# A change to a kernel

A Trainium2 kernel in raw Bass for eight cores. Each change is traced through the code before it is run; then its result is given, and at the end why.

## The inputs

From the reference program:

~~~python
kernel_name = 'mk_xattn_seq_d2_seqx_r8_3f70e7'
~~~

The reference program's inputs, by name, type and shape, before any split over the cores:

~~~text
x: float32 [32, 64, 256]
ctx_1024: float32 [32, 64, 128]
pos_1xS: int32 [1, 64]
mask_BxS_ik0: int32 [32, 64]
L0_xattn_W_mem: float32 [256, 128]
L0_xattn_W_gate: float32 [256, 512]
L0_xattn_b_gate: float32 [256]
L0_xattn_norm_w: float32 [256]
L1_xattn_ln_in_w: float32 [256]
L1_xattn_ln_post_attn_w: float32 [256]
L1_xattn_ln_post_cross_w: float32 [256]
L1_xattn_v_qkv: float32 [256, 768]
L1_xattn_l_qkv: float32 [256, 768]
L1_xattn_v_dense: float32 [256, 256]
L1_xattn_l_dense: float32 [256, 256]
L1_xattn_cq_w: float32 [256, 128]
L1_xattn_ckv_w: float32 [128, 256]
L1_xattn_cdense_w: float32 [128, 256]
L1_xattn_v_gate: float32 [256, 688]
L1_xattn_v_up: float32 [256, 688]
L1_xattn_v_down: float32 [688, 256]
L1_xattn_l_gate: float32 [256, 688]
L1_xattn_l_up: float32 [256, 688]
L1_xattn_l_down: float32 [688, 256]
~~~

## The kernel

This version passes the check below. Parts that the changes do not touch are left out, as marked.

~~~python
from contextlib import ExitStack
import concourse.bass as bass
from concourse import mybir
F32 = mybir.dt.float32
F32R = mybir.dt.float32r
I32 = mybir.dt.int32
ALU = mybir.AluOpType
ACT = mybir.ActivationFunctionType
AX_X = mybir.AxisListType.X
P = 128
B, S, D, C = 32, 64, 256, 128
CORES = 8
TOK = B * S // CORES
NT = TOK // P
KD = D // P
E = 2
HEADS = 16
HD, CHD = D // HEADS, C // HEADS
PAIRS = HEADS // 2
INNER = 688
FULL = INNER // P
LEFT = INNER - FULL * P
UP_LEFT = 64
UNITS = FULL + 1
EPS = 1e-6
MASKED = -1e30
VB, CVB = 2 * HD + 2, 2 * CHD + 2
GU = FULL * 2 * P + UP_LEFT + LEFT
QKV = 3 * D
STAGE = 8 * P
RING = 5
EPS_COL = D
AT_LN = P + S + 8
AT_TRIG = AT_LN + 3 * KD
AT_POS = AT_TRIG + 2 * HD
AT_MASK = AT_POS + S
FIXED = AT_MASK + 2 * NT
def build_program(nc, a, out):
    with ExitStack() as ctx:
        def sb(name, shape, dt=F32):
            return ctx.enter_context(nc.sbuf_tensor(name, shape, dt))
        def sem(name):
            return ctx.enter_context(nc.semaphore(name))
        def sems(name, n):
            return [sem(f"{name}{k}") for k in range(n)]
        qkv_hi, qkv_lo = sb("qkv_hi", [P, KD, E, QKV], F32R), sb("qkv_lo", [P, KD, E, QKV], F32R)
        gu_hi, gu_lo = sb("gu_hi", [P, KD * E * GU], F32R), sb("gu_lo", [P, KD * E * GU], F32R)
# ... lines 48 to 52 left out
        with (nc.sbuf_tensor("xw", [P, KD * C + KD * TOK], F32) as xw,
              nc.sbuf_tensor("cx", [P, TOK + 2 * C], F32) as cx,
              nc.sbuf_tensor("w_l0", [P, KD * D + 2 * D], F32) as w_l0,
              nc.sbuf_tensor("q0", [P, TOK], F32) as q0,
              nc.sbuf_tensor("p0", [P, 2, P], F32) as p0,
              nc.sbuf_tensor("am", [P, TOK], F32) as am,
              nc.sbuf_tensor("xn", [P, NT * D + D], F32) as xn):
            pass
        HB = 3
        hb = sb("hb", [P, HB, TOK])
        h_hi, h_lo = sb("h_hi", [P, UNITS, TOK], F32R), sb("h_lo", [P, UNITS, TOK], F32R)
        up_left = sb("up_left", [LEFT, TOK])
        t_hi, t_lo = sb("t_hi", [P, KD, E, TOK], F32R), sb("t_lo", [P, KD, E, TOK], F32R)
        f = sb("f", [P, NT, D + 1])
        res = sb("res", [P, NT, D + 1])
        sm = sb("sm", [P, NT, 2, 512])
        v_tok = sb("v_tok", [P, NT, D])
        q_t = sb("q_t", [P, NT, 2, P])
# ... lines 71 to 84 left out
        ident, causal, consts = fixed[:, 0:P], fixed[:, P:P + S], fixed[:, P + S:P + S + 8]
# ... lines 86 to 102 left out
        ps = ctx.enter_context(nc.psum_tensor("ps", [P, 8, 512], F32))
# ... lines 104 to 111 left out
        w_cdense, ln_mlp = w_late[:, at_cdense:at_cdense + D], w_late[:, at_cdense + D:]
        def SC(t, c):
            return 4 * t + c
        def G(t):
            return 4 * t + 2
        def H(t):
            return 4 * t + 3
        def unit_bank(n):
            return SC(n // 2 % NT, n % 2)
        SC0, P0T, GM, TRIG, Q0 = SC(0, 0), SC(0, 1), SC(1, 0), SC(1, 1), H(1)
        CK, CV = SC(0, 0), SC(0, 1)
        def tile(t):
            return slice(t * P, (t + 1) * P)
        def inner(n):
            return slice(0, P if n < FULL else LEFT)
        def gu_part(w, n, k=0, e=0, u=0):
            width = 2 * P if n < FULL else UP_LEFT + LEFT
            at = n * KD * E * 2 * P + (k * E + e) * width + u * P
            return w[:, at:at + min(P, width)]
        chunks = [(a["w_qkv"][k, e], P, QKV, qkv_hi[:, k, e], qkv_lo[:, k, e]) for k in range(KD) for e in range(E)]
        DENSE_CHUNK = len(chunks)
        chunks += [(a["w_dense"], P, KD * E * D, dense_hi[:, :, :].rearrange("p k n -> p (k n)"),
                    dense_lo[:, :, :].rearrange("p k n -> p (k n)"))]
        GU_CHUNK = len(chunks)
        for n in range(UNITS):
            cols = slice(n * KD * E * 2 * P, min((n + 1) * KD * E * 2 * P, KD * E * GU))
            chunks.append((a["w_gu"][:, cols], P, cols.stop - cols.start, gu_hi[:, cols], gu_lo[:, cols]))
        DOWN_CHUNK = len(chunks)
        dh, dl = (w[:, 0:FULL].rearrange("p n c -> p (n c)") for w in (down_hi, down_lo))
        for n in range(0, FULL, 2):
            cols = slice(n * E * D, min(n + 2, FULL) * E * D)
            chunks.append((a["w_down"][:, cols], P, cols.stop - cols.start, dh[:, cols], dl[:, cols]))
        chunks.append((a["w_down_left"], LEFT, E * D, down_hi[0:LEFT, FULL], down_lo[0:LEFT, FULL]))
        def turn(n):
            return n // RING + 1
        def down_chunk(n):
            return DOWN_CHUNK + (n // 2 if n < FULL else (FULL + 1) // 2)
        xw_in, cx_in, gxf_in, gate_m_in, b_in, xn_in, late_in = (
            sem(n) for n in "xw_in cx_in gxf_in gate_m_in b_in xn_in late_in".split())
        stored = sem("stored")
        raw_in, w_hi_r, w_lo_r = (sems(n, RING) for n in "raw_in w_hi_r w_lo_r".split())
        zeroed, filled, scale_r, cq_w_r = sem("zeroed"), sem("filled"), sem("scale_r"), sem("cq_w_r")
# ... lines 154 to 170 left out
        ctxt_mm, ctx_hi_r, ctx_lo_r, dense_mm, x2_v, x2_r = (
            sem(n) for n in "ctxt_mm ctx_hi_r ctx_lo_r dense_mm x2_v x2_r".split())
        x2t_mm, x2t_r, cq_mm, cq_r = sem("x2t_mm"), sem("x2t_r"), sem("cq_mm"), sem("cq_r")
        cctxt_mm, cctxt_r, cd_mm, x3_r = sem("cctxt_mm"), sem("cctxt_r"), sem("cd_mm"), sem("x3_r")
        mi_r, mi_hi_r, mi_lo_r, mit_hi_mm, mit_lo_mm, mit_hi_r, mit_lo_r = (
            sem(n) for n in "mi_r mi_hi_r mi_lo_r mit_hi_mm mit_lo_mm mit_hi_r mit_lo_r".split())
        gu_mm, th_r, tg_r, h_r, h_hi_r, h_lo_r, down_mm, y_v, y_r = (
            sem(n) for n in "gu_mm th_r tg_r h_r h_hi_r h_lo_r down_mm y_v y_r".split())
        def f32(ap):
            return ap.bitcast(F32)
        block = ctx.enter_context(nc.Block())
        @block.sync
        def _(sp):
            def load_chunk(n):
                src, rows, cols = chunks[n][:3]
                if n >= RING:
                    sp.wait_ge(w_lo_r[n % RING], turn(n - RING))
                sp.dma_start(stage[0:rows, n % RING, 0:cols], src).then_inc(raw_in[n % RING], 16)
            sp.dma_start(xw[:, :], a["xw"]).then_inc(xw_in, 16)
            sp.dma_start(cx[:, :], a["cx"]).then_inc(cx_in, 16)
            sp.dma_start(gxf[:, :], a["gxf"]).then_inc(gxf_in, 16)
            sp.dma_start(w_l0[:, 0:KD * D + D], a["w_gate_m"]).then_inc(gate_m_in, 16)
            sp.dma_start(b_row[:, :], a["b_gate"]).then_inc(b_in, 16)
            load_chunk(0)
            load_chunk(1)
            sp.dma_start(xn[:, :], a["xn"]).then_inc(xn_in, 16)
            load_chunk(2)
            load_chunk(3)
            sp.dma_start(w_late[:, :], a["w_late"]).then_inc(late_in, 16)
            for n in range(4, len(chunks)):
                load_chunk(n)
            for t in range(NT):
                sp.wait_ge(y_r, t + 1)
                sp.dma_start(out[t], y[:, t, :]).then_inc(stored, 16)
            sp.wait_ge(stored, 16 * NT)
        @block.scalar
        def _(act):
            def copy(out_, in_, scale=1.0):
                return act.activation(out_, in_, ACT.Copy, scale=scale)
            def split_chunk(n):
                _, rows, cols, hi, _ = chunks[n]
                act.wait_ge(raw_in[n % RING], 16 * turn(n))
                copy(hi, stage[0:rows, n % RING, 0:cols]).then_inc(w_hi_r[n % RING], 1)
            def squares(n, t):
                return (sm[:, t, 0, :], sm[:, t, 1, :], kblk[:, t].rearrange("p m e n -> p (m e n)"),
                        vblk[:, t].rearrange("p b h c -> p (b h c)"))[n]
            def mean_square(n, t, x, width):
                act.activation(squares(n, t)[:, 0:width], x[:, t, 0:width],
                               ACT.Square, scale=float(D) ** -0.5,
                               accum_out=mean_sq[:, n, t:t + 1]).then_inc(sq_r[n], 1)
            def ck_blocks():
                act.wait_ge(ck_mm, 1)
                for m in range(4):
                    last = copy(ckblk[:, m, :], ps[:, CK, 0:TOK], consts[:, 2 + m:3 + m])
                last.then_inc(ck_r, 1)
            def q0_out():
                act.wait_ge(q0_mm, 1)
                copy(q0[:, :], ps[:, Q0, 0:TOK], float(D) ** -0.5).then_inc(q0_r, 1)
            def exp0():
                act.wait_ge(low0_r, 1)
                act.activation(p0[:, 0, :], p0[:, 0, :], ACT.Exp).then_inc(exp0_r, 1)
            def gm_out():
                act.wait_ge(gm_mm, 1)
                copy(w_ctx[:, D:2 * D], ps[:, GM, 0:D]).then_inc(gm_r, 1)
            def p0_t_out():
                act.wait_ge(p0t_mm, 1)
                copy(p0[:, 1, :], ps[:, P0T, 0:P]).then_inc(p0t_r, 1)
            def am_out(t):
                act.wait_ge(am_mm, t + 1)
                copy(am[:, tile(t)], ps[:, H(t), 0:P]).then_inc(am_r, 1)
            def trig_out():
                act.wait_ge(trig_mm, 1)
                copy(trig[:, :, :], ps[:, TRIG, 0:2 * HD]).then_inc(trig_r, 1)
            def mask_tables():
                act.wait_ge(gxf_in, 16)
                copy(ident_r[:, :], ident)
                copy(causal_r[:, :], causal).then_inc(mask_set, 1)
            def diagonals(t):
                act.wait_ge(picks, 1)
                for e in range(E):
                    last = copy(diag[:, t, e, :], ident, pick[:, e, t:t + 1])
                last.then_inc(diag_r, 1)
            def gate(t):
                act.wait_ge(mcz_mm, t + 1)
                act.activation(f[:, t, 0:D], ps[:, G(t), D:2 * D], ACT.Tanh, scale=0.5).then_inc(tanh_r, 1)
            def squares_f(t):
                act.wait_ge(fused, t + 1)
                mean_square(0, t, f, D + 1)
            def squares_g(t):
                act.wait_ge(g_r, t + 1)
                mean_square(1, t, res, D)
            def split_ft(t):
                act.wait_ge(ft_mm, t + 1)
                act.wait_ge(scale_r, 1)
                for k in range(KD):
                    copy(t_hi[:, k, :, tile(t)], ps[:, H(t), k * E * P:(k + 1) * E * P].rearrange("p (e n) -> p e n", e=E),
                         qkv_scale[:, k:k + 1]).then_inc(ft_hi, 1)
            def trig_scale(t):
                act.wait_ge(rms_r[1], t + 1)
                if t == 0:
                    act.wait_ge(trig_r, 1)
                copy(trig_s[:, t], trig[:, :, :], rms[:, 1, t:t + 1]).then_inc(trigs_r, 1)
            def residual(t):
                act.wait_ge(rms_r[0], t + 1)
                copy(res[:, t, 0:D], res[:, t, 0:D], rms[:, 0, t:t + 1]).then_inc(x1_r, 1)
            def values_out(t):
                act.wait_ge(v_mm, t + 1)
                act.wait_ge(rms_r[1], t + 1)
                copy(v_tok[:, t, :], ps[:, H(t), 0:D], rms[:, 1, t:t + 1]).then_inc(v_r, 1)
            def fill_vblk(t):
                act.wait_ge(v_r, t + 1)
                v = v_tok[:, t, :].rearrange("p (h e c) -> p h e c", h=PAIRS, e=2)
                for b in range(2):
                    for e in range(2):
                        last = copy(vblk[64 * e:64 * e + 64, t, b, :, e * HD:(e + 1) * HD], v[64 * b:64 * b + 64, :, e, :])
                last.then_inc(vb_r, 1)
            def q_out(t):
                act.wait_ge(qt_mm, t + 1)
                copy(q_t[:, t, :, :], ps[:, G(t), 0:2 * P]).then_inc(qt_r, 1)
            def probs(t, k, c):
                act.wait_ge(low_r[k], 2 * t + c + 1)
                if k == 1:
                    act.wait_ge(rms_r[2], t + 1)
                x = sm[:, t, c, :]
                act.activation(x, x, ACT.Exp, scale=float(HD) ** -0.5 if k == 0 else rms[:, 2, t:t + 1]
                               ).then_inc(exp_r[k], 1)
            def probs_t_out(t, k, c):
                act.wait_ge(pt_mm[k], 2 * t + c + 1)
                copy(sm[:, t, c, :], ps[:, SC(t, c), :]).then_inc(pt_r[k], 1)
            def ctx_t_out(t):
                act.wait_ge(ctxt_mm, t + 1)
                copy(ctx_hi[:, t], ps[:, G(t), 0:D].rearrange("p (k n) -> p k n", k=KD)).then_inc(ctx_hi_r, 1)
            def squares_x2(t):
                act.wait_ge(x2_r, t + 1)
                mean_square(2, t, res, D + 1)
            def x2_t_out(t):
                act.wait_ge(x2t_mm, t + 1)
                copy(x2_t[:, t], ps[:, G(t), 0:D]).then_inc(x2t_r, 1)
            def cq_out(t):
                act.wait_ge(cq_mm, t + 1)
                copy(cq_t[:, t, :], ps[:, G(t), 2 * P:3 * P], float(CHD) ** -0.5).then_inc(cq_r, 1)
            def cctx_t_out(t):
                act.wait_ge(cctxt_mm, t + 1)
                copy(cctx_t[:, t, :], ps[:, G(t), 3 * P:4 * P]).then_inc(cctxt_r, 1)
            def squares_x3(t):
                act.wait_ge(cd_mm, t + 1)
                act.activation(squares(3, t)[:, 0:D + 1], ps[:, H(t), 0:D + 1], ACT.Square, scale=float(D) ** -0.5,
                               accum_out=mean_sq[:, 3, t:t + 1]).then_inc(sq_r[3], 1)
            def mi_high(t):
                act.wait_ge(mi_r, t + 1)
                act.wait_ge(rms_r[3], t + 1)
                copy(mi_hi[:, t, :], f[:, t, 0:D], rms[:, 3, t:t + 1]).then_inc(mi_hi_r, 1)
            def mi_high_out(t):
                act.wait_ge(mit_hi_mm, t + 1)
                copy(t_hi[:, :, :, tile(t)], ps[:, G(t), :].rearrange("p (k e n) -> p k e n", k=KD, e=E)
                     ).then_inc(mit_hi_r, 1)
            def tanh_unit(n):
                act.wait_ge(gu_mm, n + 1)
                if n >= HB:
                    act.wait_ge(h_lo_r, n + 1 - HB)
                r = inner(n)
                if n == FULL:
                    copy(up_left[:, :], ps[UP_LEFT:UP_LEFT + LEFT, unit_bank(n), 0:TOK])
                act.activation(hb[r, n % HB, :], ps[r, unit_bank(n), 0:TOK], ACT.Tanh, scale=0.5).then_inc(th_r, 1)
            def split_h(n):
                act.wait_ge(h_r, n + 1)
                r = inner(n)
                copy(h_hi[r, n, :], hb[r, n % HB, :]).then_inc(h_hi_r, 1)
            act.preload_act_table(ACT.Exp)
            q0_out()
            exp0()
            diagonals(0)
            diagonals(1)
            gm_out()
# ... lines 345 to 402 left out
            cctx_t_out(1)
            squares_x3(1)
            mi_high(1)
            mi_high_out(1)
            split_chunk(8)
            split_chunk(9)
            tanh_unit(0)
            split_chunk(10)
            tanh_unit(1)
            split_chunk(11)
            split_h(0)
            tanh_unit(2)
            split_chunk(12)
            split_h(1)
            tanh_unit(3)
            split_chunk(13)
            split_h(2)
            tanh_unit(4)
            split_chunk(14)
            split_h(3)
            tanh_unit(5)
            split_h(4)
            split_h(5)
        @block.vector
        def _(dve):
            def split_hi(n):
                _, rows, cols, hi, _ = chunks[n]
                dve.wait_ge(raw_in[n % RING], 16 * turn(n))
                dve.tensor_copy(hi, stage[0:rows, n % RING, 0:cols]).then_inc(w_hi_r[n % RING], 1)
            def split_lo(n):
                _, rows, cols, hi, lo = chunks[n]
                dve.wait_ge(w_hi_r[n % RING], turn(n))
                dve.tensor_tensor(lo, stage[0:rows, n % RING, 0:cols], f32(hi), ALU.subtract).then_inc(w_lo_r[n % RING], 1)
            def lo_part(out_, full, hi_part):
                return dve.tensor_tensor(out_, full, f32(hi_part), ALU.subtract)
            def weighted_sum(out_, in0, factor, in1):
                return dve.scalar_tensor_tensor(out=out_, in0=in0, scalar=factor, in1=in1, op0=ALU.mult, op1=ALU.add)
            def idle_zeros():
                dve.memset(f32(idle[:, :]), 0.0).then_inc(idle_set, 1)
            def fixed_columns():
                for x in (f, res):
                    dve.memset(x[:, :, EPS_COL:EPS_COL + 1], (EPS * D) ** 0.5)
                dve.memset(ones_row[:, :], 1.0).then_inc(zeroed, 1)
            def ones_in_blocks():
                dve.wait_ge(zeroed, 2)
                for e in range(2):
                    dve.memset(vblk[64 * e:64 * e + 64, :, :, :, 2 * HD + e:2 * HD + e + 1], 1.0)
                    last = dve.memset(cvblk[64 * e:64 * e + 64, :, :, :, 2 * CHD + e:2 * CHD + e + 1], 1.0)
                last.then_inc(filled, 1)
            def softmax0_and_picks():
# ... lines 453 to 457 left out
                dve.tensor_tensor(p, sc0, top0[:, :].unsqueeze(2).to_broadcast([P, NT, S]),
                                  ALU.subtract).then_inc(low0_r, 1)
                dve.wait_ge(gxf_in, 16)
                dve.tensor_scalar(mask_is1[:, :, :], mask_in, 1.0, None, ALU.is_equal).then_inc(is1, 1)
                dve.wait_ge(is1, 1)
                dve.scalar_tensor_tensor(out=pick[:, 0, :], in0=mask_is1[:, 0, :], scalar=consts[:, 6:7],
                                         in1=mask_is1[:, 1, :], op0=ALU.mult, op1=ALU.mult).then_inc(pick_v, 1)
                dve.wait_ge(exp0_r, 1)
                dve.tensor_reduce(sum0[:, 0, :], p, AX_X, ALU.add).then_inc(sum0_r, 1)
                dve.wait_ge(pick_v, 1)
                dve.tensor_scalar(pick[:, 1, :], pick[:, 0, :], -1.0, 1.0, ALU.mult, ALU.add).then_inc(picks, 1)
                dve.wait_ge(sum0_r, 1)
                dve.reciprocal(sum0[:, 1, :], sum0[:, 0, :]).then_inc(inv0_r, 1)
                dve.wait_ge(picks, 1)
                dve.tensor_scalar(pick_half[:, :, :], pick[:, :, :], 0.5, None, ALU.mult).then_inc(half_r, 1)
                dve.wait_ge(inv0_r, 1)
                dve.tensor_tensor(p, p, sum0[:, 1, :].unsqueeze(2).to_broadcast([P, NT, S]), ALU.mult).then_inc(p0_r, 1)
            def positions():
                dve.wait_ge(gxf_in, 16)
                dve.tensor_copy(pos_f[:, :], pos_i).then_inc(pos_done, 1)
                dve.wait_ge(pos_done, 1)
                dve.tensor_scalar(pos_neg[:, :], pos_f[:, :], 0.0, float(S), ALU.is_lt, ALU.mult).then_inc(pos_done, 1)
                dve.wait_ge(pos_done, 2)
                dve.tensor_tensor(pos_f[:, :], pos_f[:, :], pos_neg[:, :], ALU.add).then_inc(pos_done, 1)
                dve.wait_ge(pos_done, 3)
                dve.tensor_scalar(pos_f[:, :], pos_f[:, :], 0.0, float(S - 1), ALU.max, ALU.min).then_inc(pos_done, 1)
                dve.wait_ge(pos_done, 4)
                dve.tensor_scalar(onehot[:, :, :], pos_f[:, :].unsqueeze(1).to_broadcast([S, 2, S]),
                                  consts[0:S, 7:8], None, ALU.is_equal).then_inc(pos_done, 1)
            def fuse(t):
                x = f[:, t, 0:D]
                dve.wait_ge(tanh_r, t + 1)
                dve.scalar_tensor_tensor(out=x, in0=x, scalar=1.0, in1=ps[:, G(t), 0:D],
                                         op0=ALU.add, op1=ALU.mult).then_inc(gated, 1)
                dve.wait_ge(gated, t + 1)
                dve.wait_ge(xn_in, 16)
                weighted_sum(x, x, 0.5, x_tok[:, t, :]).then_inc(fused, 1)
            def weigh(t):
                dve.wait_ge(fused, t + 1)
                dve.wait_ge(xn_in, 16)
                dve.tensor_tensor(res[:, t, 0:D], f[:, t, 0:D], norm0, ALU.mult).then_inc(g_r, 1)
# ... lines 499 to 505 left out
            def rotary(t, part):
# ... lines 507 to 517 left out
                last.then_inc(rope_parts, 1)
                dve.wait_ge(rope_parts, 2 * t + (1 if part else 2))
                dve.tensor_tensor(ra, ra, rb, ALU.add).then_inc(k_rope if part else q_rope, 1)
            def k_out(t):
                dve.wait_ge(kt_mm, t + 1)
                k = ps[:, H(t), D:2 * D].rearrange("p (m n) -> p m n", m=2)
                dve.tensor_tensor(kblk[:, t], k.unsqueeze(2).to_broadcast([P, 2, 2, P]),
                                  consts[:, 0:2].unsqueeze(1).unsqueeze(3).to_broadcast([P, 2, 2, P]), ALU.mult).then_inc(kb_r, 1)
            def less_top(t, k, c):
                src = ps[:, SC(t, c), :].rearrange("p (g s) -> p g s", s=S)
# ... lines 528 to 532 left out
                dve.tensor_tensor(to, src, highest.unsqueeze(2).to_broadcast([P, 8, S]),
                                  ALU.subtract).then_inc(low_r[k], 1)
            def context(t, k):
                width, block_, to = ((HD, VB, ctx_n), (CHD, CVB, cctx_n))[k]
                dve.wait_ge(pv_mm[k], t + 1)
                pv = ps[:, H(t), 0:PAIRS * block_].rearrange("p (h c) -> p h c", c=block_)
                dve.reciprocal(inv[:, t, :, :], pv[:, :, 2 * width:block_]).then_inc(inv_r[k], 1)
                dve.wait_ge(inv_r[k], t + 1)
                to = to[:, t, :].rearrange("p (h e c) -> p h e c", h=PAIRS, e=2)
# ... lines 542 to 553 left out
            def ctx_t_low(t):
                dve.wait_ge(ctx_hi_r, t + 1)
                lo_part(ctx_lo[:, t], ps[:, G(t), 0:D].rearrange("p (k n) -> p k n", k=KD), ctx_hi[:, t]).then_inc(ctx_lo_r, 1)
            def add_dense(t):
                dve.wait_ge(x1_r, t + 1)
# ... lines 559 to 563 left out
            def x3_weigh(t):
                dve.wait_ge(sq_r[3], t + 1)
                dve.wait_ge(late_in, 16)
                dve.tensor_tensor(f[:, t, 0:D], ps[:, H(t), 0:D], ln_mlp, ALU.mult).then_inc(mi_r, 1)
            def x3_out(t):
                dve.wait_ge(sq_r[3], t + 1)
                dve.tensor_copy(res[:, t, 0:D], ps[:, H(t), 0:D]).then_inc(x3_r, 1)
            def mi_low(t):
                dve.wait_ge(mi_hi_r, t + 1)
                dve.scalar_tensor_tensor(out=mi_lo[:, t, :], in0=f[:, t, 0:D], scalar=rms[:, 3, t:t + 1],
                                         in1=f32(mi_hi[:, t, :]), op0=ALU.mult, op1=ALU.subtract).then_inc(mi_lo_r, 1)
            def mi_low_out(t):
                dve.wait_ge(mit_lo_mm, t + 1)
                dve.tensor_copy(t_lo[:, :, :, tile(t)], ps[:, H(t), :].rearrange("p (k e n) -> p k e n", k=KD, e=E)
                                ).then_inc(mit_lo_r, 1)
            def mlp(n):
                r = inner(n)
                bank, h = ps[r, unit_bank(n), :], hb[r, n % HB, :]
                dve.wait_ge(th_r, n + 1)
                dve.scalar_tensor_tensor(out=h, in0=h, scalar=1.0, in1=bank[:, 0:TOK],
                                         op0=ALU.add, op1=ALU.mult).then_inc(tg_r, 1)
                dve.wait_ge(tg_r, n + 1)
                up = bank[:, TOK:2 * TOK] if n < FULL else up_left[:, :]
                dve.tensor_tensor(h, h, up, ALU.mult).then_inc(h_r, 1)
            def result(t):
                dve.wait_ge(half_r, 1)
                dve.wait_ge(down_mm, t + 1)
                weighted_sum(res[:, t, 0:D], ps[:, H(t), 0:D], pick_half[:, 0, t:t + 1], res[:, t, 0:D]).then_inc(y_v, 1)
                dve.wait_ge(y_v, t + 1)
                second = ps[:, H(t), D:2 * D]
                if t == NT - 1:
                    second = ps[:, G(t), 0:D]
                    dve.wait_ge(down_mm, t + 2)
                weighted_sum(y[:, t, :], second, pick_half[:, 1, t:t + 1], res[:, t, 0:D]).then_inc(y_r, 1)
            idle_zeros()
            fixed_columns()
# ... lines 600 to 639 left out
            mi_low_out(0)
            context(1, 1)
            x3_weigh(1)
            x3_out(1)
            mi_low(1)
            mi_low_out(1)
            mlp(0)
            mlp(1)
            mlp(2)
            mlp(3)
            mlp(4)
            mlp(5)
            result(0)
            result(1)
        @block.gpsimd
        def _(pool):
            def split_lo(n):
                _, rows, cols, hi, lo = chunks[n]
                pool.wait_ge(w_hi_r[n % RING], turn(n))
                pool.tensor_tensor(lo, stage[0:rows, n % RING, 0:cols], f32(hi), ALU.subtract).then_inc(w_lo_r[n % RING], 1)
            def root(n, t):
                pool.wait_ge(sq_r[n], t + 1)
                pool.tensor_tensor(rms[:, n, t:t + 1], mean_sq[:, n, t:t + 1], minus_half[:, :], ALU.pow
                                   ).then_inc(rms_r[n], 1)
            def root_both(t):
                pool.wait_ge(sq_r[0], t + 1)
                pool.wait_ge(sq_r[1], t + 1)
                pool.tensor_scalar(both[:, t:t + 1], mean_sq[:, 0, t:t + 1], EPS, mean_sq[:, 1, t:t + 1],
                                   ALU.mult, ALU.add).then_inc(vsum_r, 1)
                pool.wait_ge(vsum_r, t + 1)
                pool.tensor_tensor(rms[:, 1, t:t + 1], both[:, t:t + 1], minus_half[:, :], ALU.pow
                                   ).then_inc(rms_r[1], 1)
            def h_low(n):
                r = inner(n)
                pool.wait_ge(h_hi_r, n + 1)
                pool.tensor_tensor(h_lo[r, n, :], hb[r, n % HB, :], f32(h_hi[r, n, :]), ALU.subtract).then_inc(h_lo_r, 1)
            def zero_blocks():
                pool.memset(minus_half[:, :], -0.5)
                pool.memset(vblk[:, :, :, :, :], 0.0)
                pool.memset(cvblk[:, :, :, :, :], 0.0).then_inc(zeroed, 1)
            def qkv_scales():
                pool.wait_ge(gxf_in, 16)
                pool.tensor_tensor(qkv_scale[:, :], ln[:, 0, :], ln[:, 2, :], ALU.mult).then_inc(scale_r, 1)
            def cross_q_weights():
                pool.wait_ge(late_in, 16)
                for k in range(KD):
                    last = pool.tensor_tensor(w_cq[:, k * C:(k + 1) * C], w_cq[:, k * C:(k + 1) * C],
                                              ln[:, 1, k:k + 1].to_broadcast([P, C]), ALU.mult)
                last.then_inc(cq_w_r, 1)
# ... lines 689 to 700 left out
            split_lo(7)
            root(3, 0)
            root(3, 1)
            split_lo(8)
            split_lo(9)
            split_lo(10)
            h_low(0)
            split_lo(11)
            h_low(1)
            split_lo(12)
            h_low(2)
            split_lo(13)
            h_low(3)
            split_lo(14)
            h_low(4)
            h_low(5)
        @block.tensor
        def _(pe):
            def mm(o, lhs, rhs, start=True, stop=True):
                return pe.matmul(o, lhs, rhs, start=start, stop=stop, skip_group_check=True)
            def product(o, lh, ll, rh, rl, start=False, stop=False):
                mm(o, lh, rh, start, False)
                mm(o, lh, rl, False, False)
                return mm(o, ll, rh, False, stop)
            def keep_warm(n, bank):
                for _ in range(n):
                    mm(ps[:, bank, 0:2 * P], idle[:, 0:P], idle[:, :])
            def gate_bias(t):
                pe.wait_ge(zeroed, 2)
                pe.wait_ge(b_in, 16)
                mm(ps[:, G(t), D:2 * D], ones_row[:, :], b_row[:, :], False, False)
            def q0_product():
                pe.wait_ge(xw_in, 16)
                for k in range(KD):
                    last = mm(ps[:, Q0, 0:TOK], w_mem[:, k * C:(k + 1) * C], x_t[:, k, :], k == 0, k == KD - 1)
                last.then_inc(q0_mm, 1)
            def gm_product():
                pe.wait_ge(gate_m_in, 16)
                for k in range(KD):
                    last = mm(ps[:, GM, 0:D], w_mem[:, k * C:(k + 1) * C], w_gate_m[:, k * D:(k + 1) * D], k == 0, k == KD - 1)
                last.then_inc(gm_mm, 1)
            def trig_product():
                pe.wait_ge(pos_done, 5)
                mm(ps[:, TRIG, 0:2 * HD], onehot[:, :, :], trig_tab).then_inc(trig_mm, 1)
            def gate_x(t, k):
                pe.wait_ge(gxf_in, 16)
                z = ps[:, G(t), D:2 * D]
                mm(z, x_t[:, k, tile(t)], w_gate_x[:, k * D:(k + 1) * D], k == 0, False)
# ... lines 749 to 756 left out
            def probs0_t():
                pe.wait_ge(p0_r, 1)
                pe.transpose(ps[:, P0T, 0:P], p0[:, 0, :], ident).then_inc(p0t_mm, 1)
            def attend0():
                pe.wait_ge(p0t_r, 1)
# ... lines 762 to 766 left out
            def context_gate(t):
                pe.wait_ge(gm_r, 1)
                pe.wait_ge(am_r, t + 1)
                mm(ps[:, G(t), :], am[:, tile(t)], w_ctx, False, True).then_inc(mcz_mm, 1)
            def ctx_kv():
                pe.wait_ge(late_in, 16)
# ... lines 773 to 777 left out
            def fused_t(t):
                pe.wait_ge(fused, t + 1)
                pe.wait_ge(diag_r, t + 1)
                for k in range(KD):
                    last = mm(ps[:, H(t), k * E * P:(k + 1) * E * P], f[:, t, k * P:(k + 1) * P], f32(diag[:, t]))
                last.then_inc(ft_mm, 1)
            def qkv_high(t, k):
                pe.wait_ge(ft_hi, KD * t + k + 1)
                for e in range(E):
                    pe.wait_ge(w_lo_r[(k * E + e) % RING], turn(k * E + e))
                    mm(ps[:, G(t), :], t_hi[:, k, e, tile(t)], qkv_hi[:, k, e, 0:2 * D], k + e == 0, False)
                    mm(ps[:, G(t), :], t_hi[:, k, e, tile(t)], qkv_lo[:, k, e, 0:2 * D], False, False)
            def qkv_low(t):
                for k in range(KD):
                    pe.wait_ge(ft_lo, KD * t + k + 1)
                    for e in range(E):
                        last = mm(ps[:, G(t), :], t_lo[:, k, e, tile(t)], qkv_hi[:, k, e, 0:2 * D], False, k + e == KD + E - 2)
                last.then_inc(qk_mm, 1)
# ... lines 796 to 817 left out
            def queries_t(t):
                pe.wait_ge(q_rope, t + 1)
                for i in range(2):
                    last = pe.transpose(ps[:, G(t), i * P:(i + 1) * P], sm[:, t, 0, i * P:(i + 1) * P], ident)
                last.then_inc(qt_mm, 1)
# ... lines 823 to 847 left out
            def probs_t(t, k, c):
                pe.wait_ge(exp_r[k], 2 * t + c + 1)
                for i in range(4):
                    last = pe.transpose(ps[:, SC(t, c), i * P:(i + 1) * P], sm[:, t, c, i * P:(i + 1) * P], ident)
                last.then_inc(pt_mm[k], 1)
# ... lines 853 to 868 left out
            def context_t(t):
                pe.wait_ge(ctx_r[0], t + 1)
                for k in range(KD):
                    last = pe.transpose(ps[:, G(t), k * P:(k + 1) * P], ctx_n[:, t, k * P:(k + 1) * P], ident)
                last.then_inc(ctxt_mm, 1)
            def dense(t):
                pe.wait_ge(w_lo_r[DENSE_CHUNK % RING], turn(DENSE_CHUNK))
                pe.wait_ge(ctx_hi_r, t + 1)
                for k in range(KD):
# ... lines 878 to 883 left out
            def cross_input_t(t):
                pe.wait_ge(x2_r, t + 1)
                for k in range(KD):
                    last = pe.transpose(ps[:, G(t), k * P:(k + 1) * P], res[:, t, k * P:(k + 1) * P], ident)
                last.then_inc(x2t_mm, 1)
            def cross_q(t):
                pe.wait_ge(x2t_r, t + 1)
                pe.wait_ge(cq_w_r, 1)
                for k in range(KD):
                    last = mm(ps[:, G(t), 2 * P:3 * P], w_cq[:, k * C:(k + 1) * C], x2_t[:, t, k, :], k == 0, k == KD - 1)
                last.then_inc(cq_mm, 1)
            def cross_context_t(t):
                pe.wait_ge(ctx_r[1], t + 1)
                pe.transpose(ps[:, G(t), 3 * P:4 * P], cctx_n[:, t, :], ident).then_inc(cctxt_mm, 1)
            def cross_residual(t):
                pe.wait_ge(ctx_r[1], t + 1)
                pe.wait_ge(x2_r, t + 1)
                mm(ps[:, H(t), 0:D + 1], ident, res[:, t, :], True, False)
            def cross_dense(t):
                pe.wait_ge(cctxt_r, t + 1)
                mm(ps[:, H(t), 0:D], cctx_t[:, t, :], w_cdense, False, True).then_inc(cd_mm, 1)
            def mlp_input_t(t):
                pe.wait_ge(mi_hi_r, t + 1)
                for k in range(KD):
                    last = mm(ps[:, G(t), k * E * P:(k + 1) * E * P], mi_hi[:, t, k * P:(k + 1) * P], diag[:, t])
                last.then_inc(mit_hi_mm, 1)
                pe.wait_ge(mi_lo_r, t + 1)
                pe.wait_ge(x3_r, t + 1)
                for k in range(KD):
                    last = mm(ps[:, H(t), k * E * P:(k + 1) * E * P], mi_lo[:, t, k * P:(k + 1) * P], diag[:, t])
                last.then_inc(mit_lo_mm, 1)
            def gate_up(n):
                pe.wait_ge(w_lo_r[(GU_CHUNK + n) % RING], turn(GU_CHUNK + n))
                if n == 0:
                    pe.wait_ge(mit_hi_r, NT)
                if n >= 4:
                    pe.wait_ge(h_r, n - 3)
                for low in range(2):
                    if low and n == 0:
                        pe.wait_ge(mit_lo_r, NT)
                    for u in range(2 if n < FULL else 1):
                        width = P if n < FULL else UP_LEFT + LEFT
                        o = ps[0:width, unit_bank(n), u * TOK:(u + 1) * TOK]
                        for k in range(KD):
                            for e in range(E):
                                hi, lo = gu_part(gu_hi, n, k, e, u), gu_part(gu_lo, n, k, e, u)
                                if low:
                                    last = mm(o, hi, t_lo[:, k, e, :], False, k + e == KD + E - 2)
                                else:
                                    mm(o, hi, t_hi[:, k, e, :], u + k + e == 0, False)
                                    mm(o, lo, t_hi[:, k, e, :], False, False)
                last.then_inc(gu_mm, 1)
            def down(t):
                parts = [(H(t), slice(0, E * D))] if t < NT - 1 else [(H(t), slice(0, D)), (G(t), slice(D, E * D))]
                for bank, cols in parts:
                    for n in range(UNITS):
                        if t == 0:
                            pe.wait_ge(w_lo_r[down_chunk(n) % RING], turn(down_chunk(n)))
                            pe.wait_ge(h_lo_r, n + 1)
                        r = inner(n)
                        last = product(ps[:, bank, 0:cols.stop - cols.start], h_hi[r, n, tile(t)], h_lo[r, n, tile(t)],
                                       down_hi[r, n, cols], down_lo[r, n, cols], n == 0, n == UNITS - 1)
                    last.then_inc(down_mm, 1)
            pe.wait_ge(idle_set, 1)
            keep_warm(12, H(0))
# ... lines 949 to 1012 left out
            values(1, 1, 1)
            mlp_input_t(0)
            cross_context_t(1)
            cross_residual(1)
            cross_dense(1)
            mlp_input_t(1)
            gate_up(0)
            gate_up(1)
            gate_up(2)
            gate_up(3)
            gate_up(4)
            gate_up(5)
            down(0)
            down(1)
def kernel(**inputs):
    import numpy as np
    import concourse.bacc as bacc
    from concourse.bass_utils import run_bass_kernel_spmd as run
    v = {n: np.ascontiguousarray(x) for n, x in inputs.items()}
    def by_k(w):
        return w.reshape(-1, P, w.shape[1]).transpose(1, 0, 2).reshape(P, -1)
# ... lines 1034 to 1038 left out
    split = {
        "xw": np.concatenate([w_mem, x_t], axis=2),
        "cx": np.concatenate([cx.transpose(0, 2, 1), ctx_tok], axis=2),
        "xn": np.concatenate([x.reshape(CORES, NT, P, D).transpose(0, 2, 1, 3).reshape(CORES, P, NT * D),
                              np.broadcast_to(v["L0_xattn_norm_w"], (CORES, P, D))], axis=2),
    }
# ... lines 1045 to 1047 left out
    w_qkv = np.concatenate([v[f"L1_xattn_{e}_qkv"] for e in experts], axis=1).reshape(KD, P, E, QKV).transpose(0, 2, 1, 3)
    w_dense = by_k(np.concatenate([v[f"L1_xattn_{e}_dense"] for e in experts], axis=1))
    w_late = np.concatenate([v["L1_xattn_ckv_w"], by_k(v["L1_xattn_cq_w"]), v["L1_xattn_cdense_w"],
                             np.broadcast_to(v["L1_xattn_ln_post_attn_w"], (P, D))], axis=1)
    w_gu = np.zeros((P, KD * E * GU), np.float32)
    for e, name in enumerate(experts):
        for u, (kind, left) in enumerate((("gate", 0), ("up", UP_LEFT))):
            w = v[f"L1_xattn_{name}_{kind}"].reshape(KD, P, INNER)
            for k in range(KD):
                for n in range(FULL):
                    at = n * KD * E * 2 * P + (k * E + e) * 2 * P + u * P
                    w_gu[:, at:at + P] = w[k, :, n * P:(n + 1) * P]
                at = FULL * KD * E * 2 * P + (k * E + e) * (UP_LEFT + LEFT) + left
                w_gu[:, at:at + LEFT] = w[k, :, FULL * P:]
    downs = np.concatenate([v[f"L1_xattn_{e}_down"] for e in experts], axis=1)
    ln = np.stack([v[n].reshape(KD, P).T for n in ("L1_xattn_ln_in_w", "L1_xattn_ln_post_cross_w",
                                                   "L0_xattn_norm_w")], axis=1)
    p = np.arange(P)
    fixed = np.zeros((P, FIXED), np.float32)
    fixed[:, 0:P] = np.eye(P)
# ... lines 1068 to 1091 left out
    a = {n: nc.dram_tensor(f"in_{n}", x.shape, mybir.dt.from_np(x.dtype), kind="ExternalInput").ap()
         for n, x in {**shared, **per_core[0]}.items()}
    out = nc.dram_tensor("out_y", (NT, P, D), F32, kind="ExternalOutput").ap()
# ... lines 1095 to 1099 left out
~~~

## The check

Each version is built for the chip and then run in the instruction-level simulator with its race detector on. The run must end, and the outputs must be finite and agree with the reference within bounds. A version can fail by a data race, a semaphore race, a deadlock, NaN or inf, wrong values, a read of memory that it has not written, or a refusal by the build. The simulator fills memory that was never written with NaN and refuses most reads of bytes that still belong to an earlier tile.

## Change 1, to the kernel above

~~~diff
--- before.py
+++ after.py
@@ -20,12 +20,13 @@
 INNER = 688
 FULL = INNER // P
 LEFT = INNER - FULL * P
-UP_LEFT = 64
 UNITS = FULL + 1
+WIDE = 2 * P
+PARTS = tuple(min(WIDE, INNER - at) for at in range(0, INNER, WIDE))
 EPS = 1e-6
 MASKED = -1e30
 VB, CVB = 2 * HD + 2, 2 * CHD + 2
-GU = FULL * 2 * P + UP_LEFT + LEFT
+GU = 2 * INNER
 QKV = 3 * D
 STAGE = 8 * P
 RING = 5
@@ -58,10 +59,8 @@
               nc.sbuf_tensor("am", [P, TOK], F32) as am,
               nc.sbuf_tensor("xn", [P, NT * D + D], F32) as xn):
             pass
-        HB = 3
-        hb = sb("hb", [P, HB, TOK])
+        h = sb("h", [P, NT, INNER])
         h_hi, h_lo = sb("h_hi", [P, UNITS, TOK], F32R), sb("h_lo", [P, UNITS, TOK], F32R)
-        up_left = sb("up_left", [LEFT, TOK])
         t_hi, t_lo = sb("t_hi", [P, KD, E, TOK], F32R), sb("t_lo", [P, KD, E, TOK], F32R)
         f = sb("f", [P, NT, D + 1])
         res = sb("res", [P, NT, D + 1])
@@ -116,25 +115,31 @@
             return 4 * t + 2
         def H(t):
             return 4 * t + 3
-        def unit_bank(n):
-            return SC(n // 2 % NT, n % 2)
+        def part_bank(t, j):
+            return (SC(t, 0), SC(t, 1), G(t))[j]
+        def turned_bank(t, j):
+            return (H(t), SC(t, 0), SC(t, 1))[j]
         SC0, P0T, GM, TRIG, Q0 = SC(0, 0), SC(0, 1), SC(1, 0), SC(1, 1), H(1)
         CK, CV = SC(0, 0), SC(0, 1)
         def tile(t):
             return slice(t * P, (t + 1) * P)
         def inner(n):
             return slice(0, P if n < FULL else LEFT)
-        def gu_part(w, n, k=0, e=0, u=0):
-            width = 2 * P if n < FULL else UP_LEFT + LEFT
-            at = n * KD * E * 2 * P + (k * E + e) * width + u * P
-            return w[:, at:at + min(P, width)]
+        def blocks_of(j):
+            return range(2 * j, 2 * j + (2 if j < len(PARTS) - 1 else UNITS - 2 * j))
+        def gu_part(w, j, k, e):
+            width = 2 * PARTS[j]
+            at = KD * E * 2 * WIDE * j + (k * E + e) * width
+            return w[:, at:at + width]
         chunks = [(a["w_qkv"][k, e], P, QKV, qkv_hi[:, k, e], qkv_lo[:, k, e]) for k in range(KD) for e in range(E)]
         DENSE_CHUNK = len(chunks)
         chunks += [(a["w_dense"], P, KD * E * D, dense_hi[:, :, :].rearrange("p k n -> p (k n)"),
                     dense_lo[:, :, :].rearrange("p k n -> p (k n)"))]
         GU_CHUNK = len(chunks)
-        for n in range(UNITS):
-            cols = slice(n * KD * E * 2 * P, min((n + 1) * KD * E * 2 * P, KD * E * GU))
+        for j, width in enumerate(PARTS):
+          for k in range(KD):
+            at = KD * E * 2 * WIDE * j + k * E * 2 * width
+            cols = slice(at, at + E * 2 * width)
             chunks.append((a["w_gu"][:, cols], P, cols.stop - cols.start, gu_hi[:, cols], gu_lo[:, cols]))
         DOWN_CHUNK = len(chunks)
         dh, dl = (w[:, 0:FULL].rearrange("p n c -> p (n c)") for w in (down_hi, down_lo))
@@ -144,6 +149,17 @@
         chunks.append((a["w_down_left"], LEFT, E * D, down_hi[0:LEFT, FULL], down_lo[0:LEFT, FULL]))
         def turn(n):
             return n // RING + 1
+        def h_part(t, j):
+            return h[:, t, j * WIDE:j * WIDE + PARTS[j]]
+        def part_count(t, j):
+            return t * len(PARTS) + j + 1
+        def turned_parts(t, j):
+            bank = ps[:, turned_bank(t, j), 0:2 * P].rearrange("p (n c) -> p n c", c=P)
+            n = 2 * j
+            if j < len(PARTS) - 1:
+                return [(h_hi[:, n:n + 2, tile(t)], h_lo[:, n:n + 2, tile(t)], bank)]
+            return [(h_hi[:, n, tile(t)], h_lo[:, n, tile(t)], bank[:, 0]),
+                    (h_hi[0:LEFT, n + 1, tile(t)], h_lo[0:LEFT, n + 1, tile(t)], bank[0:LEFT, 1])]
         def down_chunk(n):
             return DOWN_CHUNK + (n // 2 if n < FULL else (FULL + 1) // 2)
         xw_in, cx_in, gxf_in, gate_m_in, b_in, xn_in, late_in = (
@@ -174,8 +190,8 @@
         cctxt_mm, cctxt_r, cd_mm, x3_r = sem("cctxt_mm"), sem("cctxt_r"), sem("cd_mm"), sem("x3_r")
         mi_r, mi_hi_r, mi_lo_r, mit_hi_mm, mit_lo_mm, mit_hi_r, mit_lo_r = (
             sem(n) for n in "mi_r mi_hi_r mi_lo_r mit_hi_mm mit_lo_mm mit_hi_r mit_lo_r".split())
-        gu_mm, th_r, tg_r, h_r, h_hi_r, h_lo_r, down_mm, y_v, y_r = (
-            sem(n) for n in "gu_mm th_r tg_r h_r h_hi_r h_lo_r down_mm y_v y_r".split())
+        gu_mm, ht_mm, th_r, tg_r, h_r, h_hi_r, h_lo_r, down_mm, y_v, y_r = (
+            sem(n) for n in "gu_mm ht_mm th_r tg_r h_r h_hi_r h_lo_r down_mm y_v y_r".split())
         def f32(ap):
             return ap.bitcast(F32)
         block = ctx.enter_context(nc.Block())
@@ -324,18 +340,14 @@
                 act.wait_ge(mit_hi_mm, t + 1)
                 copy(t_hi[:, :, :, tile(t)], ps[:, G(t), :].rearrange("p (k e n) -> p k e n", k=KD, e=E)
                      ).then_inc(mit_hi_r, 1)
-            def tanh_unit(n):
-                act.wait_ge(gu_mm, n + 1)
-                if n >= HB:
-                    act.wait_ge(h_lo_r, n + 1 - HB)
-                r = inner(n)
-                if n == FULL:
-                    copy(up_left[:, :], ps[UP_LEFT:UP_LEFT + LEFT, unit_bank(n), 0:TOK])
-                act.activation(hb[r, n % HB, :], ps[r, unit_bank(n), 0:TOK], ACT.Tanh, scale=0.5).then_inc(th_r, 1)
-            def split_h(n):
-                act.wait_ge(h_r, n + 1)
-                r = inner(n)
-                copy(h_hi[r, n, :], hb[r, n % HB, :]).then_inc(h_hi_r, 1)
+            def tanh_part(t, j):
+                act.wait_ge(gu_mm, part_count(t, j))
+                act.activation(h_part(t, j), ps[:, part_bank(t, j), 0:PARTS[j]], ACT.Tanh, scale=0.5).then_inc(th_r, 1)
+            def split_h(t, j):
+                act.wait_ge(ht_mm, part_count(t, j))
+                for hi, _, turned in turned_parts(t, j):
+                    last = copy(hi, turned)
+                last.then_inc(h_hi_r, 1)
             act.preload_act_table(ACT.Exp)
             q0_out()
             exp0()
@@ -406,23 +418,23 @@
             mi_high_out(1)
             split_chunk(8)
             split_chunk(9)
-            tanh_unit(0)
+            tanh_part(0, 0)
+            tanh_part(0, 1)
+            tanh_part(0, 2)
+            split_h(0, 0)
+            split_h(0, 1)
+            split_h(0, 2)
             split_chunk(10)
-            tanh_unit(1)
+            tanh_part(1, 0)
             split_chunk(11)
-            split_h(0)
-            tanh_unit(2)
+            tanh_part(1, 1)
             split_chunk(12)
-            split_h(1)
-            tanh_unit(3)
+            tanh_part(1, 2)
             split_chunk(13)
-            split_h(2)
-            tanh_unit(4)
             split_chunk(14)
-            split_h(3)
-            tanh_unit(5)
-            split_h(4)
-            split_h(5)
+            split_h(1, 0)
+            split_h(1, 1)
+            split_h(1, 2)
         @block.vector
         def _(dve):
             def split_hi(n):
@@ -576,15 +588,18 @@
                 dve.wait_ge(mit_lo_mm, t + 1)
                 dve.tensor_copy(t_lo[:, :, :, tile(t)], ps[:, H(t), :].rearrange("p (k e n) -> p k e n", k=KD, e=E)
                                 ).then_inc(mit_lo_r, 1)
-            def mlp(n):
-                r = inner(n)
-                bank, h = ps[r, unit_bank(n), :], hb[r, n % HB, :]
-                dve.wait_ge(th_r, n + 1)
-                dve.scalar_tensor_tensor(out=h, in0=h, scalar=1.0, in1=bank[:, 0:TOK],
+            def mlp(t, j):
+                x, width, bank = h_part(t, j), PARTS[j], ps[:, part_bank(t, j), :]
+                dve.wait_ge(th_r, part_count(t, j))
+                dve.scalar_tensor_tensor(out=x, in0=x, scalar=1.0, in1=bank[:, 0:width],
                                          op0=ALU.add, op1=ALU.mult).then_inc(tg_r, 1)
-                dve.wait_ge(tg_r, n + 1)
-                up = bank[:, TOK:2 * TOK] if n < FULL else up_left[:, :]
-                dve.tensor_tensor(h, h, up, ALU.mult).then_inc(h_r, 1)
+                dve.wait_ge(tg_r, part_count(t, j))
+                dve.tensor_tensor(x, x, bank[:, width:2 * width], ALU.mult).then_inc(h_r, 1)
+            def h_low(t, j):
+                dve.wait_ge(h_hi_r, part_count(t, j))
+                for hi, lo, turned in turned_parts(t, j):
+                    last = lo_part(lo, turned, hi)
+                last.then_inc(h_lo_r, 1)
             def result(t):
                 dve.wait_ge(half_r, 1)
                 dve.wait_ge(down_mm, t + 1)
@@ -643,12 +658,18 @@
             x3_out(1)
             mi_low(1)
             mi_low_out(1)
-            mlp(0)
-            mlp(1)
-            mlp(2)
-            mlp(3)
-            mlp(4)
-            mlp(5)
+            mlp(0, 0)
+            mlp(0, 1)
+            mlp(0, 2)
+            mlp(1, 0)
+            mlp(1, 1)
+            mlp(1, 2)
+            h_low(0, 0)
+            h_low(0, 1)
+            h_low(0, 2)
+            h_low(1, 0)
+            h_low(1, 1)
+            h_low(1, 2)
             result(0)
             result(1)
         @block.gpsimd
@@ -669,10 +690,6 @@
                 pool.wait_ge(vsum_r, t + 1)
                 pool.tensor_tensor(rms[:, 1, t:t + 1], both[:, t:t + 1], minus_half[:, :], ALU.pow
                                    ).then_inc(rms_r[1], 1)
-            def h_low(n):
-                r = inner(n)
-                pool.wait_ge(h_hi_r, n + 1)
-                pool.tensor_tensor(h_lo[r, n, :], hb[r, n % HB, :], f32(h_hi[r, n, :]), ALU.subtract).then_inc(h_lo_r, 1)
             def zero_blocks():
                 pool.memset(minus_half[:, :], -0.5)
                 pool.memset(vblk[:, :, :, :, :], 0.0)
@@ -704,16 +721,10 @@
             split_lo(8)
             split_lo(9)
             split_lo(10)
-            h_low(0)
             split_lo(11)
-            h_low(1)
             split_lo(12)
-            h_low(2)
             split_lo(13)
-            h_low(3)
             split_lo(14)
-            h_low(4)
-            h_low(5)
         @block.tensor
         def _(pe):
             def mm(o, lhs, rhs, start=True, stop=True):
@@ -912,34 +923,35 @@
                 for k in range(KD):
                     last = mm(ps[:, H(t), k * E * P:(k + 1) * E * P], mi_lo[:, t, k * P:(k + 1) * P], diag[:, t])
                 last.then_inc(mit_lo_mm, 1)
-            def gate_up(n):
-                pe.wait_ge(w_lo_r[(GU_CHUNK + n) % RING], turn(GU_CHUNK + n))
-                if n == 0:
-                    pe.wait_ge(mit_hi_r, NT)
-                if n >= 4:
-                    pe.wait_ge(h_r, n - 3)
-                for low in range(2):
-                    if low and n == 0:
-                        pe.wait_ge(mit_lo_r, NT)
-                    for u in range(2 if n < FULL else 1):
-                        width = P if n < FULL else UP_LEFT + LEFT
-                        o = ps[0:width, unit_bank(n), u * TOK:(u + 1) * TOK]
-                        for k in range(KD):
-                            for e in range(E):
-                                hi, lo = gu_part(gu_hi, n, k, e, u), gu_part(gu_lo, n, k, e, u)
-                                if low:
-                                    last = mm(o, hi, t_lo[:, k, e, :], False, k + e == KD + E - 2)
-                                else:
-                                    mm(o, hi, t_hi[:, k, e, :], u + k + e == 0, False)
-                                    mm(o, lo, t_hi[:, k, e, :], False, False)
+            def gate_up(t, j):
+                pe.wait_ge(mit_hi_r, t + 1)
+                o = ps[:, part_bank(t, j), 0:2 * PARTS[j]]
+                for k in range(KD):
+                    n = GU_CHUNK + KD * j + k
+                    pe.wait_ge(w_lo_r[n % RING], turn(n))
+                    for e in range(E):
+                        mm(o, t_hi[:, k, e, tile(t)], gu_part(gu_hi, j, k, e), k + e == 0, False)
+                        mm(o, t_hi[:, k, e, tile(t)], gu_part(gu_lo, j, k, e), False, False)
+                pe.wait_ge(mit_lo_r, t + 1)
+                for k in range(KD):
+                    for e in range(E):
+                        last = mm(o, t_lo[:, k, e, tile(t)], gu_part(gu_hi, j, k, e), False, k + e == KD + E - 2)
                 last.then_inc(gu_mm, 1)
+            def turn_h(t, j):
+                pe.wait_ge(h_r, part_count(t, j))
+                for n in blocks_of(j):
+                    r = inner(n)
+                    width, at = r.stop, (n - 2 * j) * P
+                    last = pe.transpose(ps[0:width, turned_bank(t, j), at:at + P], h[:, t, n * P:n * P + width], ident)
+                last.then_inc(ht_mm, 1)
             def down(t):
                 parts = [(H(t), slice(0, E * D))] if t < NT - 1 else [(H(t), slice(0, D)), (G(t), slice(D, E * D))]
                 for bank, cols in parts:
                     for n in range(UNITS):
                         if t == 0:
                             pe.wait_ge(w_lo_r[down_chunk(n) % RING], turn(down_chunk(n)))
-                            pe.wait_ge(h_lo_r, n + 1)
+                        if bank == H(t) and n % 2 == 0:
+                            pe.wait_ge(h_lo_r, part_count(t, n // 2))
                         r = inner(n)
                         last = product(ps[:, bank, 0:cols.stop - cols.start], h_hi[r, n, tile(t)], h_lo[r, n, tile(t)],
                                        down_hi[r, n, cols], down_lo[r, n, cols], n == 0, n == UNITS - 1)
@@ -1016,12 +1028,18 @@
             cross_residual(1)
             cross_dense(1)
             mlp_input_t(1)
-            gate_up(0)
-            gate_up(1)
-            gate_up(2)
-            gate_up(3)
-            gate_up(4)
-            gate_up(5)
+            gate_up(0, 0)
+            gate_up(0, 1)
+            gate_up(0, 2)
+            gate_up(1, 0)
+            gate_up(1, 1)
+            gate_up(1, 2)
+            turn_h(0, 0)
+            turn_h(0, 1)
+            turn_h(0, 2)
+            turn_h(1, 0)
+            turn_h(1, 1)
+            turn_h(1, 2)
             down(0)
             down(1)
 def kernel(**inputs):
@@ -1051,14 +1069,12 @@
                              np.broadcast_to(v["L1_xattn_ln_post_attn_w"], (P, D))], axis=1)
     w_gu = np.zeros((P, KD * E * GU), np.float32)
     for e, name in enumerate(experts):
-        for u, (kind, left) in enumerate((("gate", 0), ("up", UP_LEFT))):
+        for u, kind in enumerate(("gate", "up")):
             w = v[f"L1_xattn_{name}_{kind}"].reshape(KD, P, INNER)
             for k in range(KD):
-                for n in range(FULL):
-                    at = n * KD * E * 2 * P + (k * E + e) * 2 * P + u * P
-                    w_gu[:, at:at + P] = w[k, :, n * P:(n + 1) * P]
-                at = FULL * KD * E * 2 * P + (k * E + e) * (UP_LEFT + LEFT) + left
-                w_gu[:, at:at + LEFT] = w[k, :, FULL * P:]
+                for j, width in enumerate(PARTS):
+                    at = KD * E * 2 * WIDE * j + ((k * E + e) * 2 + u) * width
+                    w_gu[:, at:at + width] = w[k, :, j * WIDE:j * WIDE + width]
     downs = np.concatenate([v[f"L1_xattn_{e}_down"] for e in experts], axis=1)
     ln = np.stack([v[n].reshape(KD, P).T for n in ("L1_xattn_ln_in_w", "L1_xattn_ln_post_cross_w",
                                                    "L0_xattn_norm_w")], axis=1)
~~~

### Trace

1. The hunks, in order.
- Constants: `UP_LEFT` goes. `WIDE` = 256, `PARTS` = (256, 256, 176), `GU` = 1376 in place of 1392.
- Buffers: `hb` and `up_left` go, and `h` [128, 2, 688] comes, in the region that the closed early scope also uses.
- Helpers: `part_bank` gives banks 0, 1, 2 for tile 0 and 4, 5, 6 for tile 1. `turned_bank` gives 3, 0, 1 and 7, 4, 5. `gu_part` and the gate/up chunks change layout. `h_part`, `part_count` and `turned_parts` are new.
- Semaphores: `ht_mm` is new. `gu_mm`, `th_r`, `tg_r`, `h_r`, `h_hi_r` and `h_lo_r` now count parts, 1 to 6.
- Scalar: `tanh_part` and a new `split_h`, with a new order against `split_chunk(10)` to `split_chunk(14)`.
- Vector: `mlp(t, j)`, and `h_low`, which moves here from gpsimd.
- Gpsimd: `h_low` goes, and the `split_lo` calls stay.
- Tensor: `gate_up(t, j)`, `turn_h`, and new waits in `down`.
- Host: the `w_gu` packing.

2. Do the chunk numbers still agree? The qkv chunks are 0 to 3 and the dense chunk is 4, so `GU_CHUNK` = 5. Three parts times KD = 2 give chunks 5 to 10. The down chunks over `range(0, 5, 2)` are 11, 12 and 13, and the left one is 14. That is fifteen in total, as the calls up to 14 need. Widths are 1024, 1024, 1024, 1024, 704, 704, and none exceeds `STAGE` = 1024. Their sum, 5504, equals KD·E·GU = 4·1376.

3. Does the packing match the reading? The host writes at 2048j + ((2k+e)·2+u)·width, and `gu_part` reads 2·width columns at 2048j + (2k+e)·2·width. Gate fills the first width and up the second. At j = 2, k = 1, e = 1 the read is 4096 + 3·352 = 5152 to 5504, the exact end of the tensor.

4. Are the new products legal? The output is [128, 512] or [128, 352] fp32, at most one 2 KiB bank. The first matmul has start True only at k + e = 0, so one group owns the bank. The stationary operand is a 128-column slice of `t_hi` or `t_lo`, in the same F32R dtype as the weights. This place is sound.

5. Memory shared with the early scope. The early tensors take 3072+2048+4096+1024+1024+1024+3072 = 15360 bytes per partition. With stack allocation the new layout puts `h` at 0 to 5504, `h_hi` to 11648 and `h_lo` to 17792, so `t_hi` still begins above 15360. The first write of `h` is in `tanh_part(0, 0)`, behind `gu_mm` ≥ 1, which the tensor engine raises after its printed early products. `h_lo` lies over part of `am` and over `xn`, and is written late on the vector queue. Growth is 1408 bytes less 512 from the two gate/up tensors, so 896 bytes. Several allocations are left out, so no total can be formed.

6. PSUM banks of the turned parts. `turn_h(0, 0)` writes bank 3 after `h_r` ≥ 1; bank 3's earlier reader, `mi_low_out(0)`, is covered by `pe.wait_ge(mit_lo_r, t + 1)`. `turn_h(0, 1)` writes bank 0 after `h_r` ≥ 2, when `mlp(0, 0)` has finished with it. `turn_h(0, 2)` writes bank 1 after `h_r` ≥ 3. For tile 1 the same counts are 4, 5 and 6. `down(0)` writes bank 3 after `h_lo_r` ≥ 1, so both readers are finished; `down(1)` writes bank 7 after `h_lo_r` ≥ 4. Bank 6 was last read by `mlp(1, 2)`, before `h_r` = 6. The Trainium skill's PSUM page asks for guarding by bank, and these waits do that.

7. Can the queues progress? The weight waits of `gate_up(0, j)` come first:
- j = 0: chunks 5 and 6.
- j = 1: chunks 7 and 8.
- j = 2: n = 5 + 4 + 0 = 9, then n = 5 + 4 + 1 = 10.

For n = 10 the line `pe.wait_ge(w_lo_r[n % RING], turn(n))` is `w_lo_r[0]` ≥ 3. That slot's chunks are 0, 5 and 10, one increment each, so the value 3 needs the low split of chunk 10.

8. Who makes that low split? Gpsimd's `split_lo(10)` waits on `w_hi_r[0]` ≥ turn(10) = 3. The third increment of `w_hi_r[0]` comes from the high split of chunk 10, printed on the scalar engine as `split_chunk(10)`. Some vector calls are left out. The printed passing order already has the scalar engine perform this split, so a second one of the same chunk would only add a duplicate increment.

9. Where does `split_chunk(10)` stand? The new scalar order is `split_chunk(8)`, `split_chunk(9)`, `tanh_part(0, 0)`, `tanh_part(0, 1)`, `tanh_part(0, 2)`, three `split_h` calls, and only then `split_chunk(10)`. `tanh_part(0, 2)` runs `act.wait_ge(gu_mm, part_count(t, j))` with part_count = 0·3 + 2 + 1 = 3. `gu_mm` is raised once at the end of each `gate_up`, so 3 means that `gate_up(0, 2)` has ended.

10. The cycle, by values. The scalar queue stops at `gu_mm` ≥ 3 with `gu_mm` = 2. The tensor queue is inside `gate_up(0, 2)` at k = 1, waiting for `w_lo_r[0]` = 3 with it at 2. Gpsimd is in `split_lo(10)`, waiting for `w_hi_r[0]` = 3 with it at 2. The increment is behind the scalar queue's wait, and that queue is in order. Could another increment lift any of the three? `gu_mm` is raised only in `gate_up`. Chunk 15 does not exist, so slot 0 has no later source. In the old order `tanh_unit(0)` needed only chunk 5 before `split_chunk(10)`, so there was no loop.

11. A second loop stands behind the first. `split_h(0, 0)` waits `ht_mm` ≥ 1, and `turn_h(0, 0)` is queued behind every `gate_up`, so behind chunk 10 as well. Even with `tanh_part(0, 2)` passed, `split_chunk(10)` would stay out of reach.

12. The remaining places. `h_low` on vector comes after all six `mlp` calls. Those need `th_r` up to 6, raised by scalar after the `split_h(0, *)` calls, which need only `ht_mm`. `turn_h` needs `h_r` 1 to 3, which vector gives early. No further loop appears. `turned_parts` at j = 2 limits block 5 to 48 partitions on both sides, matching the transpose's `r.stop` = 48.

13. Weighing. Layout, banks and ordering hold in the printed lines. The wait chain scalar, tensor, gpsimd, scalar depends on no timing and closes on every schedule, before any output is stored. The forecast is a deadlock, met at the third gate/up part of tile 0. A build refusal over space is a small remaining possibility that unseen allocations leave open.

Verdict before the run: it deadlocks (chance of passing: 2 in 100).

### Result

The version deadlocked.

~~~text
DeadlockException: Deadlock detected!
simulate(): machine quiescent with 50 timeline(s) still parked — deadlock:
  core 0 I-1045: parked on SemWait { wait: SyncWait { sync_type: semaphore, id: 118, ant_name: Some("w_lo_r0"), wait_mode: sem_ge_imm, wait_value: Some(3), wait_reg: None }, receive_overhead_ns: 29 }
  core 0 I-260: parked on SemWait { wait: SyncWait { sync_type: semaphore, id: 226, ant_name: Some("gu_mm"), wait_mode: sem_ge_imm, wait_value: Some(3), wait_reg: None }, receive_overhead_ns: 8 }
[cut]
~~~

## Trying a fix

Steps 9 and 10 found it: in the cut message, `gu_mm` 3 is the wait of `tanh_part(0, 2)`, and `w_lo_r0` 3 that of `gate_up(0, 2)`. `split_chunk(10)` has to precede that tanh; this also removes step 11's loop.

~~~diff
--- before.py
+++ after.py
@@ -421,9 +421,9 @@
             tanh_part(0, 0)
             tanh_part(0, 1)
+            split_chunk(10)
             tanh_part(0, 2)
             split_h(0, 0)
             split_h(0, 1)
             split_h(0, 2)
-            split_chunk(10)
             tanh_part(1, 0)
             split_chunk(11)
~~~

The load of chunk 10 needs only the low split of chunk 5, so the moved split waits on nothing behind it. Chunks 5 to 10 then serve all six `gate_up` calls, and `turn_h` follows. Counts and space stay as they were, and the build already got as far as simulation. What remains is a race over reused memory or banks, or a value fault, that the deadlock hid; the printed waits argue against both. Chance of passing: 88 in 100.

The patched version passed the check.

The run confirms that the patch cures the fault; the patched version was not run on a chip. It adds no wait and moves one split ahead of `tanh_part(0, 2)`, so no part of the change is given up. The printed code shows no other place to mend. The forecast's "needs only the low split of chunk 5" is false: the load also queues behind those of chunks 6 to 9, which wait for low splits of chunks 1 to 4.

## Why change 1 failed

The rule: an engine's queue issues in order, so an increment placed behind a wait cannot satisfy that wait, either directly or through other queues. Before the change `tanh_unit(0)` needed only `gate_up(0)`, so chunk 5, before `split_chunk(10)` ran. The cycle uses semaphore counts alone, with no dependence on timing. The Trainium skill's PSUM page calls the ScalarE queue strict FIFO, so a chip would hang too (not run).

The trace in hindsight. The forecast was right. Steps 7 to 10 decided it, and they hold. The recount of chunks (5504 columns, fifteen chunks) and of the early scope (15360 bytes) agrees. Step 11's second loop, through `ht_mm` and `turn_h(0, 0)`, is real in the failing order; the patched version does not have it, since chunk 10 is split before any `split_h`. Step 8 partly rested on left-out vector calls, and the result settles that none of them supplied chunk 10's high split. The space doubt is settled as well: the failing version was built and ran into the deadlock. The pass of the patched version bears out steps 4 to 6 and 12 within what the check covers.

To carry over. When weight chunks are regrouped, so that an early product needs a later chunk, recompute the highest chunk each product waits for. Then check that each of its splits, high and low, stands in its engine's queue ahead of every wait that depends on that product, directly or through other queues.
